# A change to a kernel

A Trainium2 kernel in raw Bass. Each change is traced through the code before it is run; then its result is given, and at the end why.

## The inputs

From the reference program:

~~~python
kernel_name = 'mk_sandwich_d1_jaxref_r8_8b0dea'
~~~

The reference program's inputs, by name, type and shape:

~~~text
L0_attn_hidden_states: float32 [8, 512, 128]
L0_attn_Wq: float32 [128, 128]
L0_attn_bq: float32 [128]
L0_attn_Wk: float32 [128, 128]
L0_attn_bk: float32 [128]
L0_attn_Wv: float32 [128, 128]
L0_attn_bv: float32 [128]
L0_attn_Wo: float32 [128, 128]
L0_attn_bo: float32 [128]
L0_attn_Wtq: float32 [2, 128]
L0_attn_btq: float32 [2]
L0_attn_Wfq: float32 [128, 2]
L0_attn_bfq: float32 [128]
L0_ffn_Wr1: float32 [128, 128]
L0_ffn_br1: float32 [128]
L0_ffn_Wr2: float32 [128, 16]
L0_ffn_br2: float32 [16]
L0_ffn_W1: float32 [16, 128, 512]
L0_ffn_b1: float32 [16, 512]
L0_ffn_W2: float32 [16, 512, 128]
L0_ffn_b2: float32 [16, 128]
~~~

## The kernel

This version passes the check below. Parts that the changes do not touch are left out, as marked.

~~~python
from contextlib import ExitStack
import concourse.bass as bass
from concourse import mybir
F32 = mybir.dt.float32
F32R = mybir.dt.float32r
BF16 = mybir.dt.bfloat16
U32 = mybir.dt.uint32
ALU = mybir.AluOpType
ACT = mybir.ActivationFunctionType
AX_X = mybir.AxisListType.X
P = 128
EPS = 1e-5
TINY_NORM = 1e-12
THRESHOLD_FACTOR = 1.25
QUANTUM = 0.1
PI_CONE = 2.0 ** -12
MASKED = -(2.0 ** 40)
EULER = 2.718281828459045
TOP = 4
CHUNK_LAG = 4
VECTOR_SLOTS = (1, 2, 5, 12, 13, 29, 30, 31, 32, 33, 50, 51, 63)
def attention_moe_kernel(nc, x_d, Wq, bq, Wk, bk, Wv, bv, Wo, bo, Wtq, btq, Wfq, bfq,
                         Wr1, br1, Wr2, br2, W1, b1, W2, b2, out_d):
    B, N, D = x_d.shape
    E, _, FF = W1.shape
    NT = N // P
    FC = FF // P
    SLOTS = E * FC
    assert D == P and N == 512 and FC == 4 and E == 16 and CHUNK_LAG == FC
    SCALE = float(D) ** -0.5
    PAIRS = float(N) * float(N)
    cT_d = nc.dram_tensor("routing_scratch", (E, B * N), F32, kind="Internal").ap()
    ctx = ExitStack()
    with ctx:
        def sb(name, shape, dt=F32):
            return ctx.enter_context(nc.sbuf_tensor(name, shape, dt))
        def sem(name):
            return ctx.enter_context(nc.semaphore(name))
        def ts(t):
            return slice(t * P, (t + 1) * P)
        def tiles(ap):
            return ap.rearrange("p (t d) -> p t d", t=NT)
        w1_hi = sb("w1_hi", [P, E, FF], F32R)
        w1_lo = sb("w1_lo", [P, E, FF], F32R)
        w2_hi = sb("w2_hi", [P, E, FC, P], F32R)
        w2_lo = sb("w2_lo", [P, E, FC, P], F32R)
        x_hi = sb("x_hi", [P, N], F32R)
        x_lo = sb("x_lo", [P, N], F32R)
# ... lines 49 to 55 left out
        ident = sb("ident", [P, P])
# ... lines 57 to 67 left out
        cols = sb("cols", [P, 70])
        quant_cols = sb("quant_cols", [P, 3])
        wfq_raw = sb("wfq_raw", [P, 2])
        quant_w = sb("quant_w", [67, P])
# ... lines 72 to 82 left out
        fmv = sb("fmv", [P, NT, 2])
        fve = sb("fve", [P, NT])
        frstd = sb("frstd", [P, NT])
        fnmean = sb("fnmean", [P, NT])
        xn = sb("xn", [P, NT, P])
        pick_raw = xn[0:NCOORD, 0:2, :]
        xnT = sb("xnT_ady_cT", [P, N])
        ady = xnT
        cT = xnT[0:E, :]
        qT = sb("qT", [P, N])
        kT = sb("kT_xfT", [P, N])
        xfT = kT
        v_sb = sb("v_sb", [P, NT, P])
        rows = v_sb
        xbc = sb("xbc_s", [P, N])
# ... lines 98 to 100 left out
        keyc = s_sb[:, :, 64:64 + NCOORD]
        ybc = sb("ybc_r1T_o", [P, N])
        r1T = ybc
        o_sb = tiles(ybc[:, :])
        cone = sb("cone", [P, N], BF16)
        mask = sb("mask", [P, N], BF16)
        prob = sb("prob", [P, N * 5 // 2])
        w_raw = prob[:, 0:N].rearrange("p (a d) -> p a d", a=4)
        wtq_row = prob[0:2, N:N + P]
        probT = sb("probT_hit", [P, N * 5 // 2])
        hit = probT[:, 0:NT * TOP * E].rearrange("p (k e) -> p k e", e=E)
        rT = probT[64:67, 0:N]
        turned = sb("turned", [NCOORD, 2, N], F32R)
# ... lines 114 to 139 left out
        def bank(name):
            return ctx.enter_context(nc.psum_tensor(name, [P, 512], F32))
        A0, A1, A2, A3 = [bank(f"A{i}") for i in range(4)]
        HB = [bank(f"HB{i}") for i in range(2)]
        YB = [bank(f"YB{i}") for i in range(2)]
        SCORES = [A0[:, 0:P], A1[:, 0:2 * P], A0[:, P:4 * P], A2[:, 0:4 * P]]
        PB = [0, P, 3 * P, 6 * P]
        KB = [0, 4 * P, 7 * P, 9 * P]
        def keys(j, lo, hi):
            return probT[:, KB[j] + (lo - j) * P:KB[j] + (hi - j) * P]
        names = """consts_in pool_setup dve_setup pe_setup
            x_loaded pool_order dve_order fin_order
            ln_stats rstd_ready xn_ready xnT_ps xnT_sb qp_ps q_ps k_ps v_ps q_sb k_sb v_ready qp_sb mean_ps a_ready
            mom_ready mom_ps norm_ready rn_ready packed var_ready std_ready turned_ps turned_sb xbc_ps ybc_ps
            xybc_sb dist_ps ady_ready mask_ready score_ps nmax_ready prob_ready probT_ps probT_act probT_dve o_ps
            s_ready xf_ready x1_ready xfT_ps xfT_sb xhi_ready xlo_ready r1_ps r1_sb logit_ps logit_sb
            dif_ready ew_ready c_ready cT_ps cT_sb cT_stored init_ps
            w_in0 w_in1 w_in2 w_hi_done w_lo_done c_in0 c_in1 h_ps g_ready hi_ready split_ready chunk_read y_free y_done
            fin_ps fin_stats fin_rstd fin_out stored dve_gate pool_gate sp_gate x_stats scalar_hi attention_normed fin_normed""".split()
        S = {n: sem(n) for n in names}
        block = ctx.enter_context(nc.Block())
        BIAS_COL = {"bq": 64, "bk": 65, "bv": 66, "bo": 67, "bfq": 68, "br1": 69}
        NROWS = 70
        NCONST = 4 + 1 + 1 + 1 + 6 + 2 + 2 + 1
        def col(name):
            return cols[:, BIAS_COL[name]:BIAS_COL[name] + 1]
        def scalar_slots(b, k):
            return (SLOTS - len(VECTOR_SLOTS)) * b + sum(i not in VECTOR_SLOTS for i in range(k + 1))
        def vector_slots(b, k):
            return len(VECTOR_SLOTS) * b + sum(i in VECTOR_SLOTS for i in range(k + 1))
        def x1_of(b):
            return tiles(x1[:, bass.ds((b % 2) * N, N)])
        def raw_of(e):
            return (c_bc[:, :, :], g[:, 0:2, :], g[:, 2:4, :])[e % RAWS].rearrange("p a n -> p (a n)")
        def run(ffn, att, fin, fb, stages, final, after=None, early=None):
            for k in range(SLOTS):
                if ffn:
                    ffn(fb, k)
                if fin and k in final:
                    final[k](fb - 1)
                if att and k in stages:
                    stages[k](fb + 1)
                if early and k in early:
                    early[k](fb + 2)
                if after:
                    after(k)
        def iterations(eng, ffn, stages, final, prologue=None, early=None):
            run(None, True, False, -1, stages, final, prologue, early)
            run(ffn, True, False, 0, stages, final, None, early)
            last = B - 2 if early else B - 1
            with eng.Fori(1, last) as b:
                run(ffn, True, True, b, stages, final, None, early)
            for b in range(last, B):
                run(ffn, b < B - 1, True, b, stages, final)
        @block.sync
        def _(sp):
            n = 0
            def const(dst, src):
                nonlocal n
                sp.dma_start(dst, src).then_inc(S["consts_in"], 16)
                n += 1
            def load_x(b):
                src = x_d[b] if isinstance(b, int) else x_d[bass.ds(b, 1)].rearrange("o n d -> (o n) d")
                sp.dma_start(x_in[:, :, :], src.rearrange("(t p) d -> p t d", p=P)).then_inc(S["x_loaded"], 16)
            def load_w(e):
                raw = raw_of(e)
                if e >= RAWS:
                    sp.wait_ge(S["w_lo_done"], e - RAWS + 1)
                sp.dma_start(raw[:, 0:FF], W1[e]).then_inc(S[f"w_in{e % RAWS}"], 16)
                sp.dma_start(raw[:, FF:2 * FF].rearrange("p (c h) -> p c h", h=P),
                             W2[e].rearrange("(c p) h -> p c h", p=P)).then_inc(S[f"w_in{e % RAWS}"], 16)
# ... lines 211 to 222 left out
            for e in range(WEIGHTS_BEFORE_SOFTMAX):
                load_w(e)
            def store_c(b):
                sp.wait_ge(S["cT_sb"], b + 1)
                sp.dma_start(cT_d[:, bass.ds(b * N, N)], cT).then_inc(S["cT_stored"], 16)
            def load_c(b, e):
                if not (isinstance(b, int) and b == 0 and e < 2):
                    sp.wait_ge(S["y_done"], E * b + e - 1)
                if e == 0:
                    sp.sem_inc(S["sp_gate"], 1)
                    sp.wait_ge(S["cT_stored"], 16 * b + 16)
                sp.dma_start(c_bc[:, e % 2, :], cT_d[e:e + 1, bass.ds(b * N, N)].broadcast_to([P, N])
                             ).then_inc(S[f"c_in{e % 2}"], 16)
            def iteration(b, att, fin):
                for e in range(2, E):
                    load_c(b, e)
                    if e == 3 and fin:
                        sp.wait_ge(S["fin_out"], b)
                        sp.dma_start(out_d[bass.ds(b - 1, 1)].rearrange("o (t p) d -> p (o t) d", p=P), o_sb
                                     ).then_inc(S["stored"], 16)
                    if e == 12 and att == 2:
                        sp.wait_ge(S["x1_ready"], b + 2)
                        load_x(b + 2)
                if att:
                    store_c(b + 1)
                    load_c(b + 1, 0)
                    load_c(b + 1, 1)
            sp.wait_ge(S["x1_ready"], 1)
            load_x(1)
            store_c(0)
            sp.wait_ge(S["w_lo_done"], E)
            load_c(0, 0)
            load_c(0, 1)
# ... lines 256 to 264 left out
        def _(pool):
            G = nc.gpsimd
            order = 0
            def setup(ins):
                nonlocal order
                order += 1
                ins.then_inc(S["pool_setup"], 1)
                pool.wait_ge(S["pool_setup"], order)
# ... lines 273 to 290 left out
            def own_wait():
                pool.sem_inc(S["pool_gate"], 1)
            def inverse_std(src, tmp, dst, shift, order_value, dst_sem):
                own_wait()
                G.tensor_scalar(shift[:, :], src[:, :, 0], -1.0, None, ALU.mult)
                G.tensor_scalar(tmp[:, :], src[:, :, 1], EPS, None, ALU.add).then_inc(S["pool_order"], 1)
                pool.wait_ge(S["pool_order"], order_value - 1)
                G.tensor_tensor(dst[:, :], tmp[:, :], mhalf[:, :], ALU.pow).then_inc(S["pool_order"], 1)
                pool.wait_ge(S["pool_order"], order_value)
                G.tensor_tensor(shift[:, :], shift[:, :], dst[:, :], ALU.mult).then_inc(S[dst_sem], 1)
            def iteration(b, att, fin):
                done = 6 * b if att else 6 * B
                done_fin = 2 * (b - 2) if fin else 0
                if att:
                    pool.wait_ge(S["ln_stats"], 3 * b + 1)
                    inverse_std(mv, ve, rstd, nmean, done + done_fin + 2, "rstd_ready")
                    done = done + 2
                if fin:
                    pool.wait_ge(S["fin_stats"], b - 1)
                    inverse_std(fmv, fve, frstd, fnmean, done + done_fin + 2, "fin_rstd")
                    done_fin = done_fin + 2
                if att:
                    pool.wait_ge(S["norm_ready"], b + 1)
                    G.tensor_tensor(rn[:, :], nrm[:, :], mhalf[:, :], ALU.pow).then_inc(S["rn_ready"], 1)
                    pool.wait_ge(S["var_ready"], b + 1)
                    G.tensor_tensor(sc[:, 6:7], sc[:, 5:6], half[:, 0:1], ALU.pow).then_inc(S["std_ready"], 1)
                    for i in (2, 3):
                        pool.wait_ge(S["ln_stats"], 3 * b + i)
                        inverse_std(mv, ve, rstd, nmean, done + done_fin + 2 * i - 2, "rstd_ready")
                    pool.wait_ge(S["dif_ready"], b + 1)
                    G.tensor_tensor(ew[:, :], euler[:, :], dif[:, :], ALU.pow).then_inc(S["ew_ready"], 1)
# ... lines 322 to 328 left out
        def _(dve):
            V = nc.vector
            n = 0
            def setup(ins):
                nonlocal n
                n += 1
                ins.then_inc(S["dve_setup"], 1)
            def own_wait():
                dve.sem_inc(S["dve_gate"], 1)
            def stats(st, src):
                for t in range(NT):
                    last = V.bn_stats(st[:, t, :], src[:, t, :])
                return last
            def aggregate(m, st):
                own_wait()
                for t in range(NT):
                    last = V.bn_aggr(m[:, t, :], st[:, t, :])
                return last
            linked = {"n": 0}
            def link(b, ins):
                linked["n"] += 1
                ins.then_inc(S["dve_order"], 1)
                dve.wait_ge(S["dve_order"], b * DVE_ORDER + linked["n"])
            def norm_in(b):
                dve.wait_ge(S["x_loaded"], 16 * b + 16)
                own_wait()
                stats(st6, x_in).then_inc(S["x_stats"], 1)
                dve.wait_ge(S["x_stats"], b + 1)
                aggregate(mv, st6).then_inc(S["ln_stats"], 1)
# ... lines 358 to 366 left out
            def centre(b):
                dve.wait_ge(S["mean_ps"], b + 1)
                link(b, V.tensor_reduce(mean2[:, :], A0[:, 2 * NT:4 * NT].rearrange("p (t c) -> p c t", c=2),
                                        AX_X, ALU.add))
                V.scalar_tensor_tensor(a[:, :, :], mean2[:, :].unsqueeze(1).broadcast_to([P, NT, 2]), -1.0 / N,
                                       qp[:, :, :], ALU.mult, ALU.add).then_inc(S["a_ready"], 1)
# ... lines 373 to 409 left out
            def threshold(b):
                dve.wait_ge(S["std_ready"], b + 1)
                link(b, V.tensor_scalar(sc[:, 7:8], sc[:, 6:7], THRESHOLD_FACTOR, None, ALU.mult))
                link(b, V.scalar_tensor_tensor(sc[:, 7:8], sc[:, 0:1], 2.0 / N, sc[:, 7:8], ALU.mult, ALU.add))
                link(b, V.tensor_scalar(lim[:, :], nrm[:, :], sc[:, 7:8], 0.5, ALU.subtract, ALU.mult))
            def pair_mask(t):
                def stage(b):
                    w = P * (t + 1)
                    dve.wait_ge(S["ady_ready"], NT * b + t + 1)
                    link(b, V.scalar_tensor_tensor(cone[:, 0:w], xbc[:, 0:w], ax12[:, t:t + 1], ady[:, 0:w],
                                                   ALU.subtract, ALU.is_gt))
                    if t >= 1:
                        dve.wait_ge(S["score_ps"], NT * b + t)
                    dve.wait_ge(S["dist_ps"], NT * b + t + 1)
                    V.scalar_tensor_tensor(mask[:, 0:w], A3[:, 0:w], lim[:, t:t + 1], cone[:, 0:w],
                                           ALU.is_lt, ALU.max).then_inc(S["mask_ready"], 1)
                return stage
            def row_max(t):
                def stage(b):
                    dve.wait_ge(S["score_ps"], NT * b + t + 1)
                    V.tensor_reduce(nmax[:, t:t + 1], SCORES[t], AX_X, ALU.max, negate=True).then_inc(S["nmax_ready"], 1)
                return stage
            def turn_prob(b):
                dve.wait_ge(S["probT_ps"], 3 * b + 2)
                for j in range(3):
                    last = V.tensor_copy(keys(j, 2, 3), A1[:, ts(j)])
                last.then_inc(S["probT_dve"], 1)
            def residual(b):
                dve.wait_ge(S["prob_ready"], b + 1)
                link(b, V.reciprocal(rinv[:, :], rsum[:, :]))
                dve.wait_ge(S["o_ps"], b + 1)
                for t in range(NT):
                    last = V.scalar_tensor_tensor(s_sb[:, t, :], A1[:, ts(t)], rinv[:, t:t + 1], xn[:, t, :],
                                                  ALU.mult, ALU.add)
                link(b, last)
                V.tensor_tensor(s_sb, tiles(A3[:, :]), s_sb, ALU.add).then_inc(S["s_ready"], 1)
            def norm_attention(b):
                dve.wait_ge(S["s_ready"], b + 1)
                own_wait()
                link(b, stats(st6, s_sb))
                aggregate(mv, st6).then_inc(S["ln_stats"], 1)
            def add_attention(b):
                dve.wait_ge(S["attention_normed"], b + 1)
                V.tensor_tensor(x1_of(b), x_in[:, :, :], s_sb, ALU.add).then_inc(S["x1_ready"], 1)
            def norm_ffn(b):
                dve.wait_ge(S["x1_ready"], b + 1)
                own_wait()
                link(b, stats(st6, x1_of(b)))
                aggregate(mv, st6).then_inc(S["ln_stats"], 1)
            def choose(b):
                dve.wait_ge(S["logit_ps"], b + 1)
                V.tensor_tensor(lg[:, :, :], A0[:, 0:NT * E].rearrange("p (t e) -> p t e", e=E),
# ... lines 462 to 467 left out
                V.tensor_tensor(dif[:, :].rearrange("p (t k) -> p t k", k=TOP), top8[:, :, 0:TOP],
                                top8[:, :, 0:1].broadcast_to([P, NT, TOP]), ALU.subtract).then_inc(S["dif_ready"], 1)
            def chosen(b):
                for t in range(NT):
                    last = V.max_index(idx8[:, t, :], top8[:, t, :], lg[:, t, :])
# ... lines 473 to 478 left out
                link(b, last)
            def routing(b):
                dve.wait_ge(S["ew_ready"], b + 1)
                ew4 = ew[:, :].rearrange("p (t k) -> p t k", k=TOP)
# ... lines 483 to 486 left out
                V.tensor_reduce(c_sb[:, :, :], hit.rearrange("p (t k) e -> p t e k", k=TOP), AX_X, ALU.add
                                ).then_inc(S["c_ready"], 1)
            def turn_routing(b):
                dve.wait_ge(S["cT_ps"], b + 1)
                V.tensor_copy(cT, A1[0:E, :]).then_inc(S["cT_sb"], 1)
                assert linked["n"] == DVE_ORDER, linked
            def split_input(b):
                dve.wait_ge(S["xhi_ready"], b + 1)
                V.tensor_tensor(x_lo[:, :], xfT[:, :], x_hi[:, :].bitcast(F32), ALU.subtract
                                ).then_inc(S["xlo_ready"], 1)
            stages = {5: quantum, 7: centre, 9: moments, 12: variance, 14: threshold,
                      15: pair_mask(0), 18: pair_mask(1), 19: row_max(0), 21: pair_mask(2), 22: row_max(1),
                      24: pair_mask(3), 25: row_max(2), 28: row_max(3), 33: turn_prob, 37: residual,
                      38: norm_attention, 43: add_attention, 44: norm_ffn, 55: choose, 56: chosen,
                      59: routing, 61: turn_routing, 62: split_input}
            early = {60: norm_in}
            def last_stats(b):
                dve.wait_ge(S["fin_ps"], b + 1)
                own_wait()
                stats(fst6, tiles(A3[:, :])).then_inc(S["fin_order"], 1)
                dve.wait_ge(S["fin_order"], b + 1)
                aggregate(fmv, fst6).then_inc(S["fin_stats"], 1)
            def last_norm(b):
                dve.wait_ge(S["fin_normed"], b + 1)
                V.tensor_tensor(o_sb, o_sb, x1_of(b), ALU.add).then_inc(S["fin_out"], 1)
            final = {6: last_stats, 11: last_norm}
            def accumulate(u, b, e):
                dve.wait_ge(S["chunk_read"], FC * (u + 1))
                dve.wait_ge(S[f"c_in{e % 2}"], 8 * E * b + 16 * (e // 2 + 1))
                yc = c_bc[:, e % 2, :]
                V.tensor_tensor(yc, YB[e % 2][:, :], yc, ALU.mult).then_inc(S["y_free"], 1)
                dve.wait_ge(S["y_free"], 2 + u + 1)
                if e == 0:
                    dve.wait_ge(S["init_ps"], b + 1)
                V.tensor_tensor(acc[:, :], (acc if e else A2)[:, :], yc, ALU.add).then_inc(S["y_done"], 1)
            def ffn(b, k):
                e, c = divmod(k, FC)
                kk = SLOTS * b + k
                first = isinstance(b, int) and kk < FC
                if k in VECTOR_SLOTS:
                    dve.wait_ge(S["g_ready"], kk + 1)
                    V.tensor_copy(h_hi[:, c, :], g[:, c, :]).then_inc(S["hi_ready"], 1)
                    dve.wait_ge(S["hi_ready"], vector_slots(b, k))
                else:
                    dve.wait_ge(S["scalar_hi"], scalar_slots(b, k))
                V.tensor_tensor(h_lo[:, c, :], g[:, c, :], h_hi[:, c, :].bitcast(F32), ALU.subtract
                                ).then_inc(S["split_ready"], 1)
                if c == FC - 1 and not first:
                    if e:
                        accumulate(E * b + e - 1, b, e - 1)
                    elif not (isinstance(b, int) and b == 0):
                        accumulate(E * b - 1, b - 1, E - 1)
            def prologue(k):
                for e in PROLOGUE.get(k, ()):
                    raw = raw_of(e)
                    dve.wait_ge(S["w_hi_done"], e + 1)
                    V.tensor_tensor(w1_lo[:, e, :], raw[:, 0:FF], w1_hi[:, e, :].bitcast(F32), ALU.subtract)
                    V.tensor_tensor(w2_lo[:, e, :, :].rearrange("p c h -> p (c h)"), raw[:, FF:2 * FF],
                                    w2_hi[:, e, :, :].rearrange("p c h -> p (c h)").bitcast(F32), ALU.subtract
                                    ).then_inc(S["w_lo_done"], 1)
# ... lines 547 to 558 left out
            dve.wait_ge(S["dve_setup"], 8)
            setup(V.scalar_tensor_tensor(quant_cols[:, 2:3], col("bfq"), QUANTUM, quant_cols[:, 2:3], ALU.mult, ALU.add))
            dve.wait_ge(S["pe_setup"], 3)
            setup(V.tensor_copy(quant_w[64:67, :], A3[0:3, 0:P]))
            assert n == DVE_SETUP
            dve.sem_inc(S["y_free"], 2)
            iterations(dve, ffn, stages, final, prologue, early)
            dve.wait_ge(S["y_done"], E * B - 1)
            accumulate(E * B - 1, B - 1, E - 1)
            last_stats(B - 1)
            last_norm(B - 1)
        @block.scalar
        def _(act):
            A = nc.scalar
            for i, w in enumerate((Wq, Wk, Wv, Wo)):
                act.dma_start(w_raw[:, i, :], w).then_inc(S["consts_in"], 16)
            act.wait_ge(S["dve_setup"], DVE_SETUP)
            def normalise(dst, src, scale, shift):
                for t in range(NT):
                    last = A.activation(dst[:, t, :], src[:, t, :], ACT.Identity, bias=shift[:, t:t + 1],
                                        scale=scale[:, t:t + 1])
                return last
            def norm_input(b):
                act.wait_ge(S["rstd_ready"], 3 * b + 1)
                normalise(xn, x_in, rstd, nmean).then_inc(S["xn_ready"], 1)
            def normed_attention(b):
                act.wait_ge(S["rstd_ready"], 3 * b + 2)
                normalise(s_sb, s_sb, rstd, nmean).then_inc(S["attention_normed"], 1)
            def ffn_input(b):
                act.wait_ge(S["rstd_ready"], 3 * b + 3)
                normalise(s_sb, x1_of(b), rstd, nmean).then_inc(S["xf_ready"], 1)
            def last_normed(b):
                act.wait_ge(S["fin_rstd"], b + 1)
                normalise(o_sb, tiles(A3[:, :]), frstd, fnmean).then_inc(S["fin_normed"], 1)
            def key(b):
                act.wait_ge(S["k_ps"], b + 1)
                A.activation(kT[:, :], A2[:, :], ACT.Identity, bias=bk_scaled[:, :], scale=SCALE
                             ).then_inc(S["k_sb"], 1)
            def upper_input(b):
                if not (isinstance(b, int) and b == 0):
                    act.wait_ge(S["h_ps"], SLOTS * b)
                A.copy(x_hi[:, :], xfT[:, :]).then_inc(S["xhi_ready"], 1)
            def turned_xn(b):
                act.wait_ge(S["xnT_ps"], b + 1)
                if not (isinstance(b, int) and b == 0):
                    act.wait_ge(S["cT_stored"], 16 * b)
                A.copy(xnT[:, :], A0[:, :]).then_inc(S["xnT_sb"], 1)
            def query(b):
                act.wait_ge(S["q_ps"], b + 1)
                A.activation(qT[:, :], A1[:, :], ACT.Identity, bias=col("bq")).then_inc(S["q_sb"], 1)
            def value(b):
                act.wait_ge(S["v_ps"], b + 1)
                A.copy(v_sb[:, :, :].rearrange("p t d -> p (t d)"), A3[:, :]).then_inc(S["v_ready"], 1)
            def coordinate_rows(b):
                act.wait_ge(S["turned_ps"], b + 1)
                A.copy(turned_keys, A1[64:64 + NCOORD, :])
                A.copy(turned_queries, A1[0:NCOORD, :])
                A.copy(rT, A1[32:35, :]).then_inc(S["turned_sb"], 1)
            def coordinate_tiles(b):
                act.wait_ge(S["xbc_ps"], b + 1)
                A.mul(xbc[:, :], A1[:, :], PI_CONE)
                act.wait_ge(S["ybc_ps"], b + 1)
                if not (isinstance(b, int) and b < 2):
                    act.wait_ge(S["stored"], 16 * (b - 1))
                A.copy(ybc[:, :], A2[:, :]).then_inc(S["xybc_sb"], 1)
            def abs_dy(t):
                def stage(b):
                    w = P * (t + 1)
                    if t == 0:
                        act.wait_ge(S["xybc_sb"], b + 1)
                        act.wait_ge(S["var_ready"], b + 1)
                    else:
                        act.wait_ge(S["mask_ready"], NT * b + t)
                    A.activation(ady[:, 0:w], ybc[:, 0:w], ACT.Abs, bias=nay[:, t:t + 1]).then_inc(S["ady_ready"], 1)
                return stage
            def softmax(b):
                act.wait_ge(S["nmax_ready"], NT * b + NT)
                for t in range(NT):
                    m = A.activation(prob[:, PB[t]:PB[t] + P * (t + 1)], SCORES[t], ACT.Exp, bias=nmax[:, t:t + 1],
                                     accum_out=rsum[:, t:t + 1])
                m.then_inc(S["prob_ready"], 1)
            def turn_prob3(b):
                act.wait_ge(S["probT_ps"], 3 * b + 1)
                for j in range(NT):
                    m = A.copy(keys(j, 3, 4), A0[:, ts(j)])
                m.then_inc(S["probT_act"], 1)
            def turn_prob01(b):
                act.wait_ge(S["probT_ps"], 3 * b + 3)
                A.copy(keys(0, 0, 2), A2[:, 0:2 * P])
                A.copy(keys(1, 1, 2), A2[:, 2 * P:3 * P]).then_inc(S["probT_act"], 1)
            def turned_xf(b):
                act.wait_ge(S["xfT_ps"], b + 1)
                A.copy(xfT[:, :], A2[:, :]).then_inc(S["xfT_sb"], 1)
            def router_hidden(b):
                act.wait_ge(S["r1_ps"], b + 1)
                A.activation(r1T[:, :], A3[:, :], ACT.Relu, bias=col("br1")).then_inc(S["r1_sb"], 1)
            stages = {1: norm_input, 3: turned_xn, 5: query, 9: key, 12: coordinate_rows, 13: value,
                      14: coordinate_tiles, 15: abs_dy(0), 18: abs_dy(1), 21: abs_dy(2), 24: abs_dy(3), 29: softmax,
                      32: turn_prob3, 34: turn_prob01, 43: normed_attention, 49: ffn_input, 51: turned_xf,
                      53: router_hidden, 63: upper_input}
            final = {11: last_normed}
            def ffn(b, k):
                e, c = divmod(k, FC)
                kk = SLOTS * b + k
                act.wait_ge(S["h_ps"], kk + 1)
                A.activation(g[:, c, :], HB[c % 2][:, :], ACT.Gelu, bias=cols[:, k:k + 1]).then_inc(S["g_ready"], 1)
                if k not in VECTOR_SLOTS:
                    act.wait_ge(S["g_ready"], kk + 1)
                    A.copy(h_hi[:, c, :], g[:, c, :]).then_inc(S["scalar_hi"], 1)
            def prologue(k):
                for e in PROLOGUE.get(k, ()):
                    raw = raw_of(e)
                    act.wait_ge(S[f"w_in{e % RAWS}"], 32 * (e // RAWS + 1))
                    A.copy(w1_hi[:, e, :], raw[:, 0:FF])
                    A.copy(w2_hi[:, e, :, :].rearrange("p c h -> p (c h)"), raw[:, FF:2 * FF]
                           ).then_inc(S["w_hi_done"], 1)
# ... lines 675 to 677 left out
        def _(pe):
            T = nc.tensor
# ... lines 680 to 683 left out
            T.transpose(A1[:, 0:2], wtq_row, ident[0:2, 0:2])
            T.transpose(A1[:, P:P + NROWS], rows[0:NROWS, 0, :], ident[0:NROWS, 0:NROWS]).then_inc(S["pe_setup"], 1)
            pe.wait_ge(S["dve_setup"], 3)
            T.matmul(A1[:, 0:P], w_raw[:, 2, :], wT[:, 3, :], start=True, stop=True)
            T.matmul(A2[:, 0:1], wT[:, 3, :], col("bv"), start=True, stop=True).then_inc(S["pe_setup"], 1)
            pe.wait_ge(S["dve_setup"], 9)
            T.transpose(A3[0:3, 0:P], quant_cols[:, :], ident[:, :]).then_inc(S["pe_setup"], 1)
            pe.wait_ge(S["dve_setup"], DVE_SETUP)
            def turn_xn(b):
                pe.wait_ge(S["xn_ready"], b + 1)
                if not (isinstance(b, int) and b == 0):
                    pe.wait_ge(S["logit_sb"], b)
                for t in range(NT):
                    last = T.transpose(A0[:, ts(t)], xn[:, t, :], ident[:, :])
                last.then_inc(S["xnT_ps"], 1)
            def quantum_query(b):
                pe.wait_ge(S["xnT_sb"], b + 1)
                for t in range(NT):
                    last = T.matmul(A0[:, 2 * t:2 * t + 2], xnT[:, ts(t)], wtqT[:, :], start=True, stop=True)
                last.then_inc(S["qp_ps"], 1)
                if not (isinstance(b, int) and b == 0):
                    pe.wait_ge(S["cT_sb"], b)
                T.matmul(A1[:, :], wT[:, 0, :], xnT[:, :], start=True, stop=True).then_inc(S["q_ps"], 1)
            def mean(b):
                pe.wait_ge(S["qp_sb"], b + 1)
                T.matmul(A0[:, 2 * NT:4 * NT], ones[:, :], qp[:, :, :].rearrange("p t c -> p (t c)"),
                         start=True, stop=True).then_inc(S["mean_ps"], 1)
            def key(b):
                if not (isinstance(b, int) and b == 0):
                    pe.wait_ge(S["y_done"], E * (b - 1) + 1)
                T.matmul(A2[:, :], wT[:, 1, :], xnT[:, :], start=True, stop=True).then_inc(S["k_ps"], 1)
            def values(b):
                if not (isinstance(b, int) and b < 2):
                    pe.wait_ge(S["fin_normed"], b - 1)
                for t in range(NT):
                    last = T.matmul(A3[:, ts(t)], xnT[:, ts(t)], wT[:, 2, :], start=True, stop=True)
                last.then_inc(S["v_ps"], 1)
# ... lines 721 to 729 left out
            def spread(b):
                pe.wait_ge(S["turned_sb"], b + 1)
                T.matmul(A1[:, :], pick[:, 0, :], turned_keys, start=True, stop=True).then_inc(S["xbc_ps"], 1)
                pe.wait_ge(S["k_sb"], b + 1)
                T.matmul(A2[:, :], pick[:, 1, :], turned_keys, start=True, stop=True).then_inc(S["ybc_ps"], 1)
            def distance(t):
                def stage(b):
                    w = P * (t + 1)
                    if t == 0:
                        pe.wait_ge(S["v_ready"], b + 1)
                    else:
                        pe.wait_ge(S["mask_ready"], NT * b + t)
                    T.matmul(A3[:, 0:w], turned_queries[:, ts(t)], turned_keys[:, 0:w], start=True, stop=True
                             ).then_inc(S["dist_ps"], 1)
                return stage
            def scores(t):
                def stage(b):
                    w = P * (t + 1)
                    s = SCORES[t]
                    if t == 0:
                        pe.wait_ge(S["var_ready"], b + 1)
                        pe.wait_ge(S["xybc_sb"], b + 1)
                    if t == 2:
                        pe.wait_ge(S["nmax_ready"], NT * b + 1)
                    T.matmul(s, qT[:, ts(t)], kT[:, 0:w], start=True, stop=False)
                    T.matmul(s[:, ts(t)], mask_w[:, :], tri[:, :], start=False, stop=False)
                    pe.wait_ge(S["mask_ready"], NT * b + t + 1)
                    T.matmul(s, mask_w[:, :], mask[:, 0:w], start=False, stop=True).then_inc(S["score_ps"], 1)
                return stage
            def scores_then_distance(t):
                def stage(b):
                    distance(t + 1)(b)
                    scores(t)(b)
                return stage
            def transpose_prob(b):
                pe.wait_ge(S["prob_ready"], b + 1)
                for t, dst in ((3, [A0[:, ts(j)] for j in range(4)]), (2, [A1[:, ts(j)] for j in range(3)])):
                    for j in range(t + 1):
                        last = T.transpose(dst[j], prob[:, PB[t] + j * P:PB[t] + (j + 1) * P], ident[:, :])
                    last.then_inc(S["probT_ps"], 1)
                T.transpose(A2[:, ts(0)], prob[:, PB[0]:PB[0] + P], ident[:, :])
                T.transpose(A2[:, ts(1)], prob[:, PB[1]:PB[1] + P], ident[:, :])
                T.transpose(A2[:, ts(2)], prob[:, PB[1] + P:PB[1] + 2 * P], ident[:, :]).then_inc(S["probT_ps"], 1)
            def quantum_output(b):
                for t in range(NT):
                    T.matmul(A3[:, ts(t)], rT[:, ts(t)], quant_w[64:67, :], start=True, stop=True)
            def weigh_values(b):
                pe.wait_ge(S["probT_act"], 2 * b + 2)
                pe.wait_ge(S["probT_dve"], b + 1)
                for t in range(NT):
                    for j in range(t + 1):
                        last = T.matmul(A1[:, ts(t)], keys(j, t, t + 1), v_sb[:, j, :], start=(j == 0), stop=(j == t))
                last.then_inc(S["o_ps"], 1)
            def turn_xf(b):
                pe.wait_ge(S["xf_ready"], b + 1)
                for t in range(NT):
                    last = T.transpose(A2[:, ts(t)], s_sb[:, t, :], ident[:, :])
                last.then_inc(S["xfT_ps"], 1)
            def router_up(b):
                pe.wait_ge(S["xfT_sb"], b + 1)
                T.matmul(A3[:, :], wr1[:, :], xfT[:, :], start=True, stop=True).then_inc(S["r1_ps"], 1)
            def router_down(b):
                pe.wait_ge(S["r1_sb"], b + 1)
                for t in range(NT):
                    last = T.matmul(A0[:, t * E:(t + 1) * E], r1T[:, ts(t)], wr2[:, :], start=True, stop=True)
                last.then_inc(S["logit_ps"], 1)
            def turn_routing(b):
                pe.wait_ge(S["c_ready"], b + 1)
                for t in range(NT):
                    last = T.transpose(A1[0:E, ts(t)], c_sb[:, t, :], ident[:, :])
                last.then_inc(S["cT_ps"], 1)
            def weigh_biases(b):
                pe.wait_ge(S["cT_sb"], b + 1)
                T.matmul(A2[:, :], b2_sb[:, :], cT, start=True, stop=True).then_inc(S["init_ps"], 1)
            stages = {3: turn_xn, 5: quantum_query, 7: mean, 9: key, 12: coordinates, 13: values, 14: spread,
                      15: distance(0), 18: scores_then_distance(0), 21: scores_then_distance(1),
                      24: scores_then_distance(2), 27: scores(3), 31: quantum_output, 32: transpose_prob,
                      36: weigh_values, 51: turn_xf, 53: router_up, 55: router_down, 61: turn_routing}
            def last_turn(b):
                pe.wait_ge(S["y_done"], E * (b + 1))
                for t in range(NT):
                    last = T.transpose(A3[:, ts(t)], acc[:, ts(t)], ident[:, :])
                last.then_inc(S["fin_ps"], 1)
            final = {5: last_turn}
            def down(u, e, c):
                pe.wait_ge(S["split_ready"], FC * u + c + 1)
                if c == 0:
                    pe.wait_ge(S["y_free"], u + 1)
                y = YB[e % 2][:, :]
                T.matmul(y, w2_hi[:, e, c, :], h_hi[:, c, :], start=(c == 0), stop=False)
                T.matmul(y, w2_lo[:, e, c, :], h_hi[:, c, :], start=False, stop=False)
                T.matmul(y, w2_hi[:, e, c, :], h_lo[:, c, :], start=False, stop=(c == FC - 1)
                         ).then_inc(S["chunk_read"], 1)
            def ffn(b, k):
                e, c = divmod(k, FC)
                kk = SLOTS * b + k
                zero = isinstance(b, int) and b == 0
                if e:
                    down(E * b + e - 1, e - 1, c)
                elif not zero:
                    down(E * b - 1, E - 1, c)
                if k == 2:
                    weigh_biases(b)
                if k == 0:
                    pe.wait_ge(S["xhi_ready"], b + 1)
                if zero and c == 0:
                    pe.wait_ge(S["w_lo_done"], e + 1)
                if not (zero and k < 2):
                    pe.wait_ge(S["g_ready"], kk - 1)
                T.matmul(HB[c % 2][:, :], w1_hi[:, e, ts(c)], x_hi[:, :], start=True, stop=False)
                T.matmul(HB[c % 2][:, :], w1_lo[:, e, ts(c)], x_hi[:, :], start=False, stop=False)
                if k == 0:
                    pe.wait_ge(S["xlo_ready"], b + 1)
                T.matmul(HB[c % 2][:, :], w1_hi[:, e, ts(c)], x_lo[:, :], start=False, stop=True).then_inc(S["h_ps"], 1)
            iterations(pe, ffn, stages, final)
            for c in range(FC):
                down(E * B - 1, E - 1, c)
            last_turn(B - 1)
POOL_SETUP = 17
DVE_SETUP = 10
DVE_ORDER = 32
WEIGHTS_BEFORE_SOFTMAX = 16
NCOORD = 10
RAWS = 3
PROLOGUE = {}
for _e in range(16):
    PROLOGUE.setdefault(1 + _e * 3 // 2, []).append(_e)
_INS = ["L0_attn_hidden_states", "L0_attn_Wq", "L0_attn_bq", "L0_attn_Wk", "L0_attn_bk", "L0_attn_Wv", "L0_attn_bv",
        "L0_attn_Wo", "L0_attn_bo", "L0_attn_Wtq", "L0_attn_btq", "L0_attn_Wfq", "L0_attn_bfq",
        "L0_ffn_Wr1", "L0_ffn_br1", "L0_ffn_Wr2", "L0_ffn_br2", "L0_ffn_W1", "L0_ffn_b1", "L0_ffn_W2", "L0_ffn_b2"]
def kernel(**inputs):
# ... lines 861 to 866 left out
    for name in _INS:
        a = _np.ascontiguousarray(inputs[name])
        arrays[f"in_{name}_dram"] = a
        args.append(nc.dram_tensor(f"in_{name}_dram", a.shape, _mybir.dt.from_np(a.dtype), kind="ExternalInput").ap())
    shape = inputs[_INS[0]].shape
    args.append(nc.dram_tensor("out_0_dram", tuple(shape), _mybir.dt.float32, kind="ExternalOutput").ap())
# ... lines 873 to 876 left out
~~~

## The check

Each version is built for the chip and then run in the instruction-level simulator with its race detector on. The run must end, and the outputs must be finite and agree with the reference within bounds. A version can fail by a data race, a semaphore race, a deadlock, NaN or inf, wrong values, a read of memory that it has not written, or a refusal by the build. The simulator fills memory that was never written with NaN and refuses most reads of bytes that still belong to an earlier tile.

## Change 1, to the kernel above

~~~diff
--- before.py
+++ after.py
@@ -18,7 +18,8 @@
 EULER = 2.718281828459045
 TOP = 4
 CHUNK_LAG = 4
-VECTOR_SLOTS = (1, 2, 5, 12, 13, 29, 30, 31, 32, 33, 50, 51, 63)
+VECTOR_SLOTS = (1, 2, 5, 12, 13, 14, 30, 31, 32, 33, 34, 52, 53, 63)
+SPARE_SLOT = 32
 def attention_moe_kernel(nc, x_d, Wq, bq, Wk, bk, Wv, bv, Wo, bo, Wtq, btq, Wfq, bfq,
                          Wr1, br1, Wr2, br2, W1, b1, W2, b2, out_d):
     B, N, D = x_d.shape
@@ -86,9 +87,7 @@
         fnmean = sb("fnmean", [P, NT])
         xn = sb("xn", [P, NT, P])
         pick_raw = xn[0:NCOORD, 0:2, :]
-        xnT = sb("xnT_ady_cT", [P, N])
-        ady = xnT
-        cT = xnT[0:E, :]
+        xnT = sb("xnT", [P, N])
         qT = sb("qT", [P, N])
         kT = sb("kT_xfT", [P, N])
         xfT = kT
@@ -104,7 +103,9 @@
         o_sb = tiles(ybc[:, :])
         cone = sb("cone", [P, N], BF16)
         mask = sb("mask", [P, N], BF16)
-        prob = sb("prob", [P, N * 5 // 2])
+        prob = sb("prob_ady_cT", [P, N * 5 // 2])
+        ady = prob[:, 0:N]
+        cT = prob[0:E, 0:N]
         w_raw = prob[:, 0:N].rearrange("p (a d) -> p a d", a=4)
         wtq_row = prob[0:2, N:N + P]
         probT = sb("probT_hit", [P, N * 5 // 2])
@@ -163,6 +164,8 @@
         NCONST = 4 + 1 + 1 + 1 + 6 + 2 + 2 + 1
         def col(name):
             return cols[:, BIAS_COL[name]:BIAS_COL[name] + 1]
+        def up_bank(k):
+            return A3 if k == SPARE_SLOT else HB[k % 2]
         def scalar_slots(b, k):
             return (SLOTS - len(VECTOR_SLOTS)) * b + sum(i not in VECTOR_SLOTS for i in range(k + 1))
         def vector_slots(b, k):
@@ -171,8 +174,10 @@
             return tiles(x1[:, bass.ds((b % 2) * N, N)])
         def raw_of(e):
             return (c_bc[:, :, :], g[:, 0:2, :], g[:, 2:4, :])[e % RAWS].rearrange("p a n -> p (a n)")
-        def run(ffn, att, fin, fb, stages, final, after=None, early=None):
+        def run(ffn, att, fin, fb, stages, final, after=None, early=None, own=None):
             for k in range(SLOTS):
+                if own and k in own:
+                    own[k](fb)
                 if ffn:
                     ffn(fb, k)
                 if fin and k in final:
@@ -183,14 +188,14 @@
                     early[k](fb + 2)
                 if after:
                     after(k)
-        def iterations(eng, ffn, stages, final, prologue=None, early=None):
+        def iterations(eng, ffn, stages, final, prologue=None, early=None, own=None):
             run(None, True, False, -1, stages, final, prologue, early)
-            run(ffn, True, False, 0, stages, final, None, early)
+            run(ffn, True, False, 0, stages, final, None, early, own)
             last = B - 2 if early else B - 1
             with eng.Fori(1, last) as b:
-                run(ffn, True, True, b, stages, final, None, early)
+                run(ffn, True, True, b, stages, final, None, early, own)
             for b in range(last, B):
-                run(ffn, b < B - 1, True, b, stages, final)
+                run(ffn, b < B - 1, True, b, stages, final, None, None, own)
         @block.sync
         def _(sp):
             n = 0
@@ -234,6 +239,10 @@
                 sp.dma_start(c_bc[:, e % 2, :], cT_d[e:e + 1, bass.ds(b * N, N)].broadcast_to([P, N])
                              ).then_inc(S[f"c_in{e % 2}"], 16)
             def iteration(b, att, fin):
+                if not (isinstance(b, int) and b == 0):
+                    store_c(b)
+                    load_c(b, 0)
+                    load_c(b, 1)
                 for e in range(2, E):
                     load_c(b, e)
                     if e == 3 and fin:
@@ -243,10 +252,6 @@
                     if e == 12 and att == 2:
                         sp.wait_ge(S["x1_ready"], b + 2)
                         load_x(b + 2)
-                if att:
-                    store_c(b + 1)
-                    load_c(b + 1, 0)
-                    load_c(b + 1, 1)
             sp.wait_ge(S["x1_ready"], 1)
             load_x(1)
             store_c(0)
@@ -495,11 +500,12 @@
                 V.tensor_tensor(x_lo[:, :], xfT[:, :], x_hi[:, :].bitcast(F32), ALU.subtract
                                 ).then_inc(S["xlo_ready"], 1)
             stages = {5: quantum, 7: centre, 9: moments, 12: variance, 14: threshold,
-                      15: pair_mask(0), 18: pair_mask(1), 19: row_max(0), 21: pair_mask(2), 22: row_max(1),
-                      24: pair_mask(3), 25: row_max(2), 28: row_max(3), 33: turn_prob, 37: residual,
-                      38: norm_attention, 43: add_attention, 44: norm_ffn, 55: choose, 56: chosen,
-                      59: routing, 61: turn_routing, 62: split_input}
+                      16: pair_mask(0), 19: pair_mask(1), 20: row_max(0), 22: pair_mask(2), 23: row_max(1),
+                      25: pair_mask(3), 26: row_max(2), 29: row_max(3), 34: turn_prob, 39: residual,
+                      41: norm_attention, 46: add_attention, 47: norm_ffn, 58: choose, 59: chosen,
+                      62: routing, 63: split_input}
             early = {60: norm_in}
+            own = {0: turn_routing}
             def last_stats(b):
                 dve.wait_ge(S["fin_ps"], b + 1)
                 own_wait()
@@ -509,7 +515,7 @@
             def last_norm(b):
                 dve.wait_ge(S["fin_normed"], b + 1)
                 V.tensor_tensor(o_sb, o_sb, x1_of(b), ALU.add).then_inc(S["fin_out"], 1)
-            final = {6: last_stats, 11: last_norm}
+            final = {7: last_stats, 14: last_norm}
             def accumulate(u, b, e):
                 dve.wait_ge(S["chunk_read"], FC * (u + 1))
                 dve.wait_ge(S[f"c_in{e % 2}"], 8 * E * b + 16 * (e // 2 + 1))
@@ -562,7 +568,7 @@
             setup(V.tensor_copy(quant_w[64:67, :], A3[0:3, 0:P]))
             assert n == DVE_SETUP
             dve.sem_inc(S["y_free"], 2)
-            iterations(dve, ffn, stages, final, prologue, early)
+            iterations(dve, ffn, stages, final, prologue, early, own)
             dve.wait_ge(S["y_done"], E * B - 1)
             accumulate(E * B - 1, B - 1, E - 1)
             last_stats(B - 1)
@@ -600,8 +606,6 @@
                 A.copy(x_hi[:, :], xfT[:, :]).then_inc(S["xhi_ready"], 1)
             def turned_xn(b):
                 act.wait_ge(S["xnT_ps"], b + 1)
-                if not (isinstance(b, int) and b == 0):
-                    act.wait_ge(S["cT_stored"], 16 * b)
                 A.copy(xnT[:, :], A0[:, :]).then_inc(S["xnT_sb"], 1)
             def query(b):
                 act.wait_ge(S["q_ps"], b + 1)
@@ -627,6 +631,8 @@
                     if t == 0:
                         act.wait_ge(S["xybc_sb"], b + 1)
                         act.wait_ge(S["var_ready"], b + 1)
+                        if not (isinstance(b, int) and b == 0):
+                            act.wait_ge(S["cT_stored"], 16 * b)
                     else:
                         act.wait_ge(S["mask_ready"], NT * b + t)
                     A.activation(ady[:, 0:w], ybc[:, 0:w], ACT.Abs, bias=nay[:, t:t + 1]).then_inc(S["ady_ready"], 1)
@@ -652,16 +658,16 @@
             def router_hidden(b):
                 act.wait_ge(S["r1_ps"], b + 1)
                 A.activation(r1T[:, :], A3[:, :], ACT.Relu, bias=col("br1")).then_inc(S["r1_sb"], 1)
-            stages = {1: norm_input, 3: turned_xn, 5: query, 9: key, 12: coordinate_rows, 13: value,
-                      14: coordinate_tiles, 15: abs_dy(0), 18: abs_dy(1), 21: abs_dy(2), 24: abs_dy(3), 29: softmax,
-                      32: turn_prob3, 34: turn_prob01, 43: normed_attention, 49: ffn_input, 51: turned_xf,
-                      53: router_hidden, 63: upper_input}
-            final = {11: last_normed}
+            stages = {1: norm_input, 3: turned_xn, 5: query, 11: key, 12: coordinate_rows,
+                      14: coordinate_tiles, 15: value, 16: abs_dy(0), 19: abs_dy(1), 22: abs_dy(2), 25: abs_dy(3),
+                      30: softmax, 33: turn_prob3, 35: turn_prob01, 46: normed_attention, 52: ffn_input,
+                      53: turned_xf, 55: router_hidden, 63: upper_input}
+            final = {13: last_normed}
             def ffn(b, k):
                 e, c = divmod(k, FC)
                 kk = SLOTS * b + k
                 act.wait_ge(S["h_ps"], kk + 1)
-                A.activation(g[:, c, :], HB[c % 2][:, :], ACT.Gelu, bias=cols[:, k:k + 1]).then_inc(S["g_ready"], 1)
+                A.activation(g[:, c, :], up_bank(k)[:, :], ACT.Gelu, bias=cols[:, k:k + 1]).then_inc(S["g_ready"], 1)
                 if k not in VECTOR_SLOTS:
                     act.wait_ge(S["g_ready"], kk + 1)
                     A.copy(h_hi[:, c, :], g[:, c, :]).then_inc(S["scalar_hi"], 1)
@@ -771,6 +777,8 @@
                 T.transpose(A2[:, ts(1)], prob[:, PB[1]:PB[1] + P], ident[:, :])
                 T.transpose(A2[:, ts(2)], prob[:, PB[1] + P:PB[1] + 2 * P], ident[:, :]).then_inc(S["probT_ps"], 1)
             def quantum_output(b):
+                if not (isinstance(b, int) and b == 0):
+                    pe.wait_ge(S["g_ready"], SLOTS * (b - 1) + SPARE_SLOT + 1)
                 for t in range(NT):
                     T.matmul(A3[:, ts(t)], rT[:, ts(t)], quant_w[64:67, :], start=True, stop=True)
             def weigh_values(b):
@@ -801,16 +809,17 @@
             def weigh_biases(b):
                 pe.wait_ge(S["cT_sb"], b + 1)
                 T.matmul(A2[:, :], b2_sb[:, :], cT, start=True, stop=True).then_inc(S["init_ps"], 1)
-            stages = {3: turn_xn, 5: quantum_query, 7: mean, 9: key, 12: coordinates, 13: values, 14: spread,
-                      15: distance(0), 18: scores_then_distance(0), 21: scores_then_distance(1),
-                      24: scores_then_distance(2), 27: scores(3), 31: quantum_output, 32: transpose_prob,
-                      36: weigh_values, 51: turn_xf, 53: router_up, 55: router_down, 61: turn_routing}
+            stages = {3: turn_xn, 5: quantum_query, 7: mean, 11: key, 12: coordinates, 14: spread, 15: values,
+                      16: distance(0), 19: scores_then_distance(0), 22: scores_then_distance(1),
+                      25: scores_then_distance(2), 28: scores(3), 33: transpose_prob, 35: quantum_output,
+                      37: weigh_values, 53: turn_xf, 55: router_up, 57: router_down}
+            own = {0: turn_routing, 3: weigh_biases}
             def last_turn(b):
                 pe.wait_ge(S["y_done"], E * (b + 1))
                 for t in range(NT):
                     last = T.transpose(A3[:, ts(t)], acc[:, ts(t)], ident[:, :])
                 last.then_inc(S["fin_ps"], 1)
-            final = {5: last_turn}
+            final = {6: last_turn}
             def down(u, e, c):
                 pe.wait_ge(S["split_ready"], FC * u + c + 1)
                 if c == 0:
@@ -828,20 +837,19 @@
                     down(E * b + e - 1, e - 1, c)
                 elif not zero:
                     down(E * b - 1, E - 1, c)
-                if k == 2:
-                    weigh_biases(b)
                 if k == 0:
                     pe.wait_ge(S["xhi_ready"], b + 1)
                 if zero and c == 0:
                     pe.wait_ge(S["w_lo_done"], e + 1)
-                if not (zero and k < 2):
-                    pe.wait_ge(S["g_ready"], kk - 1)
-                T.matmul(HB[c % 2][:, :], w1_hi[:, e, ts(c)], x_hi[:, :], start=True, stop=False)
-                T.matmul(HB[c % 2][:, :], w1_lo[:, e, ts(c)], x_hi[:, :], start=False, stop=False)
+                h = up_bank(k)[:, :]
+                if not (zero and k < 2) and k != SPARE_SLOT:
+                    pe.wait_ge(S["g_ready"], kk - (3 if k == SPARE_SLOT + 2 else 1))
+                T.matmul(h, w1_hi[:, e, ts(c)], x_hi[:, :], start=True, stop=False)
+                T.matmul(h, w1_lo[:, e, ts(c)], x_hi[:, :], start=False, stop=False)
                 if k == 0:
                     pe.wait_ge(S["xlo_ready"], b + 1)
-                T.matmul(HB[c % 2][:, :], w1_hi[:, e, ts(c)], x_lo[:, :], start=False, stop=True).then_inc(S["h_ps"], 1)
-            iterations(pe, ffn, stages, final)
+                T.matmul(h, w1_hi[:, e, ts(c)], x_lo[:, :], start=False, stop=True).then_inc(S["h_ps"], 1)
+            iterations(pe, ffn, stages, final, own=own)
             for c in range(FC):
                 down(E * B - 1, E - 1, c)
             last_turn(B - 1)
~~~

### Trace

1. The diff, in order.
- `VECTOR_SLOTS` goes from 13 to 14 entries, and `SPARE_SLOT = 32` is new; touches `scalar_hi`, `hi_ready` counts.
- `ady` and `cT` move from `xnT` to `prob[:, 0:N]` and `prob[0:E, 0:N]`.
- `up_bank` puts slot 32 in A3 instead of HB0.
- `run`/`iterations` get `own[k](fb)`, run before `ffn(fb, k)`.
- Sync: `store_c` and the first two `load_c` move from the end of an iteration to the start of the next.
- DVE: stage slots shift, `turn_routing` goes to `own[0]`, finals to 7 and 14.
- ACT: the `cT_stored` wait moves from `turned_xn` to `abs_dy(0)`; slots shift; gelu reads `up_bank(k)`.
- PE: `quantum_output` gets a `g_ready` wait and goes from 31 to 35, while `transpose_prob` goes from 32 to 33; `values` goes after `spread`; `turn_routing`, `weigh_biases` become `own`; `last_turn` goes to 6; `ffn` waits change around slot 32.

2. Slot counts. `scalar_slots` and `vector_slots` are computed from the tuple, and both ACT and DVE test `k in VECTOR_SLOTS`. With 14 entries the scalar count per iteration is 50, and each use derives it from the same tuple. No constant disagrees.

3. `prob` shared by `ady`, `cT` and the probabilities. Can `abs_dy(0)(b+1)` overwrite `cT` of b while it is read? Its readers are the DMA in `store_c(b)` and PE's `weigh_biases(b)`. `abs_dy(0)` waits `cT_stored` >= 16*(b+1), which covers the DMA. It also waits `xybc_sb`, which ACT raises after `ybc_ps`; PE raises that in `spread` at slot 14, after `weigh_biases` at slot 3, and the Trainium skill's TensorE page says matmuls complete in program order. Covered.
Can softmax overwrite `ady` early? `softmax` waits `nmax_ready` 4b+4, raised by `row_max(3)` after `pair_mask(3)`, whose read of `ady` is followed by a `link` wait. Covered. `turn_routing` writing `cT` waits `cT_ps`, raised by PE after its transposes of `prob`. Covered too.
In trip 0 `w_raw` and `wtq_row` occupy `prob`; their printed PE readers precede `ybc_ps` on the PE queue.

4. SBUF growth: `xnT` and `prob` keep their sizes, so nothing grows.

5. `own`. PE `turn_routing(0)` runs at slot 0 of run 0; it waits `c_ready` 1, raised by DVE `routing` at slot 62 of the prologue run. DVE `turn_routing(0)` then waits `cT_ps` 1. Its `assert linked["n"] == DVE_ORDER` runs before `quantum` at 5; the reset of the count is in left-out lines, but no printed `link` falls between `routing` and this assert. `quantum_query(b)` waits `cT_sb` >= b before writing A1, which equals the count after `turn_routing(b-1)`. Holds.

6. Sync. Trip 1: `store_c(1)` waits `cT_sb` 2 (DVE slot 0 of run 1), `load_c(1, 0)` waits `y_done` 15 (slot 63 of run 0), `load_c(1, 1)` waits `y_done` 16 (slot 3 of run 1). DVE first needs `c_in0` for it at slot 7. Does anything circle back? `load_x(1)` still precedes `store_c(0)`, so `norm_in(1)` in the prologue can finish. The output store waits `fin_out` from DVE slot 14 and ACT's `coordinate_tiles` at 14 waits `stored`; DVE's `last_norm` needs ACT slot 13 and, through DVE's `ffn` ahead of it, ACT's gelu of slot 14, which ACT issues before `coordinate_tiles`. No cycle.

7. A3 and slot 32. Before slot 32 A3 was read by `pair_mask(3)`; PE waited `mask_ready` 4b+4 in `scores(3)` at 28. In the last iteration the final read is ACT slot 13, and PE has since waited for later `g_ready` values. HB0 last served slot 30: slot 34 waits `g_ready` >= kk-3 = 64b+31, which is gelu of slot 30. Slot 33 waits 64b+32, gelu of slot 31. Slot 36 waits 64b+35, gelu of slot 34. `quantum_output` waits 64(b-1)+33, the gelu that empties A3. The bank handover closes.

8. `values` after `spread`. `values` at 15 waits `fin_normed` >= b-1, met by ACT slot 13 of the same run; ACT `value` at 15 and PE `distance(0)` at 16 follow through `v_ps` and `v_ready`. `spread` waits `turned_sb` and `k_sb`. `coordinates` is partly left out; nothing printed links it to `values`. `key` at 11 waits `y_done` 16(b-1)+1, produced at DVE slot 7.

9. The swap of `quantum_output` and `transpose_prob`. `quantum_output` reads `rT[:, ts(t)]` for t = 0..3, and `rT = probT[64:67, 0:N]`: columns 0 to 511 of partitions 64 to 66. What writes those bytes around it? `keys(j, lo, hi)` is `probT[:, KB[j] + (lo - j) * P : ...]` on all 128 partitions, with KB[0] = 0:
- ACT `turn_prob3`: `keys(0, 3, 4)` = columns 384 to 511.
- DVE `turn_prob`: `keys(0, 2, 3)` = columns 256 to 383.
- ACT `turn_prob01`: `keys(0, 0, 2)` = columns 0 to 255.
Together they cover all of `rT`.

10. Was there an order, and is there one now? Before, PE ran `quantum_output` at 31, then `transpose_prob` at 32, whose `.then_inc(S["probT_ps"], 1)` released the three writers; the reads completed before the increments. Now `transpose_prob` at 33 raises `probT_ps` to 3b+1, 3b+2, 3b+3, and only later does PE issue the `rT` matmuls. `turn_prob3` waits only `probT_ps` 3b+1; `turn_prob` only 3b+2; `turn_prob01` only 3b+3.
Does some other wait hold either side? In the prologue run (b = 0) `ffn` is None and the new wait is skipped, so PE goes from the third transpose group straight into `quantum_output` with no wait, while ACT may already be writing columns 384 to 511. The writers wait on nothing that PE raises after `quantum_output`, and PE does not wait on `probT_act` until `weigh_values` at 37.
For b >= 1 the added `g_ready` wait covers ACT's gelu of slot 32, which precedes `turn_prob3` at 33; PE's slot 35 matmul waits gelu of slot 33, also before it. Neither orders the two.

11. Consequence. PE reads of `rT` and the ACT and DVE writes of the same bytes have no ordering on any trip. If a write lands first, the quantum term uses transposed probabilities in place of coordinates; this is finite but wrong. The race itself already exists in the prologue run.

12. Remaining places: `residual` at 39 reads A3 after `o_ps`, which follows `quantum_output` on PE. `choose` at 58 waits `logit_ps` from 57, and `norm_in` at 60 stays after it, so `mv` is still protected. `hit` is written after `o_ps`-dependent stages. No second fault appears.

13. Weighing: the aliasing of `rT` with the probability transposes is met first, in attention of batch 0, and no semaphore closes it. No deadlock or build refusal stands before it in the printed lines. With the race detector on, the forecast is a data race on `probT`, partitions 64 to 66, between PE's `quantum_output` and ACT's `turn_prob3` or the other copies; wrong values would be the effect behind it.

Verdict before the run: it fails with a data race (chance of passing: 4 in 100).

### Result

The version failed with a data race.

~~~text
RaceCondition: Single-core race (core 0)
WRITE(probT_hit) without proper synchronization with prior op READ(probT_hit) which is PE instruction #61, but this WRITE is only synchronized with PE instructions through #51.
Prior Instruction I-3983 :  PE Matmult out=[dt.float32@A3_set+384:[[512, 128], [1, 128]]] in=[dt.float32@quant_w_set+8192:[[128, 3], [1, 128]], dt.float32@probT_hit_set+82304:[[1280, 3], [1, 128]]] start_tensor_calc=True stop_tensor_calc=True tile_size=(32, 128) tile_position=(64, 0) 
Current Instruction I-2863 : ACT TensorCopy wait:S[probT_ps]>=1 out=[dt.float32@probT_hit_set+384:[[1280, 128], [1, 128]]] in=[dt.float32@A0_set:[[512, 128], [1, 128]]] 
~~~

## Trying a fix

Steps 9 and 10 found this fault. The READ, PE Matmult I-3983 at tile_position (64, 0), is `quantum_output`; the WRITE, ACT I-2863 at probT_hit+384, is `turn_prob3`, whose `S[probT_ps]>=1` covers PE only through #51, not #61. Slot 35 set it off.

~~~diff
--- before.py
+++ after.py
@@ -812,5 +812,5 @@
             stages = {3: turn_xn, 5: quantum_query, 7: mean, 11: key, 12: coordinates, 14: spread, 15: values,
                       16: distance(0), 19: scores_then_distance(0), 22: scores_then_distance(1),
-                      25: scores_then_distance(2), 28: scores(3), 33: transpose_prob, 35: quantum_output,
+                      25: scores_then_distance(2), 28: scores(3), 32: quantum_output, 33: transpose_prob,
                       37: weigh_values, 53: turn_xf, 55: router_up, 57: router_down}
             own = {0: turn_routing, 3: weigh_biases}
~~~

At slot 32 all `rT` reads precede every `probT_ps` increment on PE, so the waits of ACT and DVE cover them. `ffn` at 32 comes first; the kept `g_ready` wait lets its gelu empty A3, and that gelu needs nothing PE issues later, so no deadlock. No count or space changes. The remaining risk is a second fault in the shifted slots or the new `prob` aliases, hidden by this early race. Chance of passing: 88 in 100.

The patched version passed the check.

The run confirms that the moved stage closes the race and that no second fault shows in the simulator; the patched version was not run on a chip. This is a cure. It gives up the change's order of `transpose_prob` before `quantum_output`. Where attention runs, PE also waits for slot 32's gelu before slot 33, so the looser wait at 34 adds nothing. Calling `quantum_output` first in slot 33's stage would keep slot 33 ahead; this was not run.

## Why change 1 failed

Where another engine overwrites shared bytes, some wait ahead of the overwriting has to cover the last read of them; here, in the prologue run, the only candidate was the wait on `probT_ps`. In the first passing kernel `quantum_output` at 31 preceded `transpose_prob` at 32; the Trainium skill's TensorE page says matmuls start and complete in program order, so the increments covered the `rT` reads.

A chip would be exposed too: the skill's overview calls unsynchronised access to the same memory a real hazard, and early copies would replace coordinates with probabilities (not run).

The trace in hindsight. The verdict before the run was right. Step 9 decided it, by finding that the `keys(0, …)` copies cover columns 0 to 511 of `rT`; step 10 followed with the lost order. Step 13 put first the pair that the run then reported. Step 5's reset of `linked`, step 8's `coordinates` and step 12's `hit` rested on left-out lines. The patched version passed with the moved `cT`, the spare bank and the new sync order unaltered, which supports steps 3 and 5 to 8 without proving each one alone. The trace named no second fault, and the run showed none.

To carry over. When a producer and a reader of an aliased buffer are reordered on one engine, check whether the semaphore that releases the overwriting engine is still incremented after the last read of the alias, or whether another wait orders the two.
